# A change to a kernel

A Trainium2 kernel in Tile. Each change is traced through the code before it is run; then its result is given, and at the end why.

## The inputs

From the reference program:

~~~python
kernel_name = 'mk_adj_resnorm_d4_adj_256_c5a1b3'
~~~

The reference program's inputs, by name, type and shape:

~~~text
x: float32 [3327, 256]
adj: float32 [3327, 3327]
L0_gnn_W: float32 [256, 512]
L1_gnn_gcn_w: float32 [256, 256]
L1_gnn_gcn_b: float32 [256]
L1_gnn_ln_g: float32 [256]
L1_gnn_ln_b: float32 [256]
L1_gnn_w_in: float32 [256, 1024]
L1_gnn_conv_w: float32 [512, 4]
L1_gnn_conv_b: float32 [512]
L1_gnn_w_xp: float32 [512, 48]
L1_gnn_w_dt: float32 [16, 512]
L1_gnn_b_dt: float32 [512]
L1_gnn_A_log: float32 [512, 16]
L1_gnn_D_skip: float32 [512]
L1_gnn_w_out: float32 [512, 256]
L2_gnn_W: float32 [256, 256]
L2_gnn_attn_src: float32 [1, 256]
L2_gnn_attn_dst: float32 [1, 256]
L3_gnn_W1: float32 [64, 256]
L3_gnn_W2: float32 [64, 64]
L3_gnn_W3: float32 [64, 256]
L3_gnn_U1: float32 [2, 256, 256]
L3_gnn_U2: float32 [2, 256, 256]
L3_gnn_ln_g: float32 [256]
L3_gnn_ln_b: float32 [256]
~~~

## The kernel

This version passes the check below. Parts that the changes do not touch are left out, as marked.

~~~python
import math
from contextlib import ExitStack, nullcontext
import concourse.bass as bass
import concourse.tile as tile
from concourse import mybir
from concourse.masks import make_identity
from concourse._compat import with_exitstack
F32 = mybir.dt.float32
BF16 = mybir.dt.bfloat16
I32 = mybir.dt.int32
AF = mybir.ActivationFunctionType
ALU = mybir.AluOpType
AX = mybir.AxisListType
PSUM = bass.MemoryType.PSUM
DRAM = bass.MemoryType.DRAM
P = 128
D = 256
EPS = 1e-5
JH = 13
J0 = 4
JC = 9
JM = 3
TILE = 122
AHEAD = 96
SPLIT = 54
WC = 512
DI = 512
NG = DI // P
DS = 16
DTR = 16
DA = 64
BIG = 40.0
TOP_P = 0.9
NEG = -1e30
SEG = 128
RP0, RPT = 6, 6
UNDER = 24.0
HUGE = 1e38
J3 = 5
# ... lines 40 to 45 stand in the diff
    nc = tc.nc
    nt = -(-n // P)
    npad = nt * P
    nh = nt // 2
    consts = ctx.enter_context(tc.tile_pool(name="consts", bufs=1))
    keep = ctx.enter_context(tc.tile_pool(name="keep", bufs=1))
    small = ctx.enter_context(tc.tile_pool(name="small", bufs=4))
    ident = consts.tile([P, P], F32, name="ident")
    make_identity(nc, ident)
    eps_t = consts.tile([P, 1], F32, name="eps_t")
    nc.vector.memset(eps_t, EPS)
    rdeg = consts.tile([P, nt], F32, name="rdeg")
    X = keep.tile([P, nt, D], F32, name="X")
    F = keep.tile([P, nt, D + 1], F32, name="F")
# ... lines 60 to 71 left out
        nc.scalar.activation(std, var, AF.Sqrt, bias=eps_t)
# ... lines 73 to 85 left out
    def transposed(pool, psum, src, name):
        pt = psum.tile([P, D // P, P], F32, name="ps")
# ... lines 88 to 93 left out
        pa = psum.tile([P, 2, WC], F32, name="acc")
        own, mix = pa[:, 0, :], pa[:, 1, :]
        p1, p2, p5 = (own[:, k * (HD + 1):(k + 1) * (HD + 1)] for k in range(3))
        p3, p4, p6, p7 = (mix[:, k * HD:(k + 1) * HD] for k in range(4))
        for j0 in range(0, nh, JS):
            m = min(JS, nh - j0)
            at = atp.tile([P, 2, 2, JS, P], F32, name="at")
            for r in range(2):
                nc.sync.dma_start(at[:, r, :, :m, :], a["adjT"][2 * i + r].rearrange("p (h j) r -> p h j r", h=2)[:, :, j0:j0 + m, :])
            cb = cmb.tile([P, 3, JS, P], F32, name="cb")
# ... lines 104 to 119 left out
        acc = psum.tile([P, D], F32, name="acc")
        for j0 in range(0, nt, 4):
            m = min(4, nt - j0)
            pt = psum.tile([P, 4, P], F32, name="ps")
            for j in range(m):
                nc.tensor.transpose(pt[:, j, :], w[:, (j0 + j) * P:(j0 + j + 1) * P], ident)
            wt = pool.tile([P, 4, P], F32, name="wt", bufs=3)
# ... lines 127 to 131 left out
    wkq = [keep.tile([P, 2, 2 * DA], F32, name=f"wkq{h}") for h in range(2)]
# ... lines 133 to 138 left out
            pt = psum.tile([DA, P], F32, name="ps")
# ... lines 140 to 142 left out
            pw = psum.tile([P, DA], F32, name="ps")
# ... lines 144 to 146 left out
    with tc.tile_pool(name="l1b", bufs=1) as wpool, tc.tile_pool(name="l1at", bufs=2) as l1at:
        X0 = F[:, :, :D]
        with tc.tile_pool(name="l0", bufs=1) as pool, tc.tile_pool(name="l0w", bufs=2) as work, \
                tc.tile_pool(name="l0at", bufs=3) as atp, tc.tile_pool(name="l0c", bufs=2) as cmb, \
                tc.tile_pool(name="l0p", bufs=2, space=PSUM) as psum:
            xa = pool.tile([P, nt, D + 1], F32, name="xa")
# ... lines 153 to 163 left out
                    xt = work.tile([P, D // P, J0 * P], F32, name="xt")
# ... lines 165 to 206 left out
        with tc.tile_pool(name="l1aw", bufs=1) as cwork, tc.tile_pool(name="l1c", bufs=2) as ch, \
                tc.tile_pool(name="l1t", bufs=4) as tmp, tc.tile_pool(name="l1s", bufs=2) as work, \
                tc.tile_pool(name="l1y", bufs=1, space=PSUM) as ypsum, \
                tc.tile_pool(name="l1p", bufs=1, space=PSUM) as psum, \
                tc.tile_pool(name="l1a", bufs=2, space=PSUM) as apsum, \
                tc.tile_pool(name="l1d", bufs=1, space=DRAM) as l1d, \
                tc.tile_pool(name="l1q", bufs=1, space=PSUM) as cpsum:
# ... lines 214 to 221 left out
            rest, part = scratch()[:rows3, 0, :D], wpool.tile([rows3, D], BF16, name="part")
# ... lines 223 to 276 left out
                def __init__(self, engine):
                    self.engine = engine
                def __getattr__(self, name):
                    op = getattr(self.engine, name)
                    if not pinned:
                        return op
                    return lambda *x, **k: tc.keep_in_program_order(op(*x, **k))
# ... lines 284 to 300 left out
                    return psum.tile([P, WC], F32, name="ps")
                banks[c].append(banks[c].pop(0))
                x = banks[c][-1]
                return psum.tile([P, WC], F32, name="ps") if x == "ps" else ypsum.tile([P, DI], F32, name=x)
# ... lines 305 to 319 left out
                        cb = cpsum.tile([P, DI], F32, name="cb")
# ... lines 321 to 324 left out
                            at = l1at.tile([P, JC, P], F32, name="at")
# ... lines 326 to 353 left out
                    def turn(it=it, h=h):
                        c = next(x for x in range(nch) if it * P < ends[x])
                        i = it * P - starts[c]
                        if i == 0:
                            hTs[c] = ch.tile([P, D // P, WC], F32, name="hT", bufs=3)
                        pt = psum.tile([P, WC], F32, name="ps")
                        for k in range(2):
                            ten.transpose(pt[:, k * P:(k + 1) * P], h[:, k * P:(k + 1) * P], ident)
                        for k in range(2):
                            act.activation(hTs[c][:, k, i:i + P], pt[:, k * P:(k + 1) * P], AF.Identity,
                                                 scale=g1[:, k:k + 1], bias=b1[:, k:k + 1])
# ... lines 365 to 427 left out
                po = cpsum.tile([P, WC], F32, name="cb")
# ... lines 429 to 444 left out
                def __init__(self, c):
                    self.c, self.w = c, ends[c] - starts[c]
# ... lines 447 to 498 left out
                def finish(self):
                    c, w, e1 = self.c, self.w, self.e1
                    vec.tensor_sub(e1, e1, self.e)
                    vec.scalar_tensor_tensor(e1, self.v, 0.0, e1, op0=ALU.max, op1=ALU.add)
                    du = ch.tile([P, NG, WC], F32, name="du", bufs=1)[:, :, :w]
                    vec.tensor_mul(du, e1, us[c])
                    xs[c] = e1, du
# ... lines 506 to 513 left out
                ps = psum.tile([P, DI], F32, name="ps")
# ... lines 515 to 568 left out
                po = psum.tile([P, WC], F32, name="ps")[:, :D]
# ... lines 570 to 609 left out
            for k, (c, s) in enumerate(states):
# ... lines 611 to 703 left out
                part = min(q, max(0, SPLIT - 4 * m - duty(c, s) // 2)) if len(uses) > 1 else q
# ... lines 705 to 717 left out
            for i in range(m):
# ... lines 719 to 722 left out
                measured(mv, X[:, it, :])
# ... lines 724 to 726 left out
                act.activation(X[:, it, :], X[:, it, :], AF.Identity, scale=rs, bias=nb)
                ready = it + 1
                while valued < ready:
                    values(True)
            values(True)
    half = nt // 2 * P
    nseg = npad // SEG
    with tc.tile_pool(name="l3", bufs=1) as pool, tc.tile_pool(name="l3d", bufs=1, space=DRAM) as dram:
        kT = [pool.tile([2 * DA, half], F32, name=f"kT{p}") for p in range(2)]
        qd = [dram.tile([nt, 2 * DA, P], F32, name=f"qd{p}") for p in range(2)]
        mhalf = pool.tile([P, 1], F32, name="mhalf")
        nc.vector.memset(mhalf, -0.5)
# ... lines 739 to 748 stand in the diff
            nc.scalar.copy(q[query, :], ps[query, :])
            for x in (0, DA):
                nc.sync.dma_start(qd[p][it, x:x + DA, :], q[query, :])
        xf0 = F[:, nt - 1, :D]
        q0 = F[:, nt - 2, :P]
        def spread_first(acc, at_tile):
            for j0 in range(0, nt, JH):
                m = min(JH, nt - j0)
                at = at_tile()
                nc.sync.dma_start(at[:, :m, :], a["adjT"][0][:, j0:j0 + m, :])
                for j in range(m):
                    x = nc.tensor.matmul(acc, at[:, j, :], X[:, j0 + j, :],
                                         start=(j0 + j == 0), stop=(j0 + j == nt - 1))
                    if j0 + j == nt - 8:
                        yield x
            nc.gpsimd.tensor_scalar(xf0, X[:, 0, :], rdeg[:, 0:1], None, op0=ALU.mult)
            nc.vector.scalar_tensor_tensor(xf0, acc, rdeg[:, 0:1], xf0, op0=ALU.mult, op1=ALU.add)
            nc.sync.dma_start(q0, qd[0][0])
        def layer2_any():
            with tc.tile_pool(name="l2", bufs=1) as pool, tc.tile_pool(name="l2w", bufs=2) as work, \
                    tc.tile_pool(name="l2p", bufs=3, space=PSUM) as psum:
# ... lines 770 to 775 left out
                for it in range(nt):
                    xt = transposed(work, psum, X[:, it, :], "xt")
                    po = psum.tile([P, D], F32, name="acc")
# ... lines 779 to 781 left out
                    for k, v in enumerate((asr, ads)):
                        scr = work.tile([P, D], F32, name="scr")
                        nc.vector.scalar_tensor_tensor(scr, H[:, it, :], 1.0, v, op0=ALU.mult, op1=ALU.mult,
                                                       accum_out=col[:, it, k:k + 1])
                for j0 in range(0, nt, 4):
                    m = min(4, nt - j0)
                    pt = psum.tile([P, 4, P], F32, name="ps")
# ... lines 789 to 801 left out
                    neg = small.tile([P, 1], F32, name="neg")
# ... lines 803 to 823 left out
                    key_and_query(work, psum.tile([P, P], F32, name="ps"), 0, it, xt)
                halves = iter(ats)
                for _ in spread_first(psum.tile([P, D], F32, name="acc"), lambda: next(halves)):
                    pass
        with tc.tile_pool(name="l2c", bufs=1) as cpool:
# ... lines 829 to 832 left out
            with tc.tile_pool(name="l2a", bufs=1) as wpool, \
# ... lines 834 to 840 left out
                    pt = psum.tile([P, 4, P], F32, name="ps")
# ... lines 842 to 858 left out
                pm = psum.tile([2, P], F32, name="ps")
# ... lines 860 to 864 left out
                ps = psum.tile([1, 1], F32, name="ps")
# ... lines 866 to 874 left out
            def layer2():
                with tc.tile_pool(name="l2", bufs=1) as pool, tc.tile_pool(name="l2w", bufs=2) as work, \
                        tc.tile_pool(name="l2at", bufs=4) as atp, \
                        tc.tile_pool(name="l2p", bufs=3, space=PSUM) as psum:
                    def project(it):
                        xt = transposed(work, psum, X[:, it, :], "xt")
                        key_and_query(work, psum.tile([P, P], F32, name="ps"), 0, it, xt)
                    for it in range(nt):
                        acc = psum.tile([P, D + 1], F32, name="acc")
                        for j0 in range(0, nt, JH):
                            m = min(JH, nt - j0)
                            if it:
                                at = atp.tile([P, JH, P], F32, name="at")
                                nc.sync.dma_start(at[:, :m, :], a["adjT"][it][:, j0:j0 + m, :])
                            else:
                                at = ats[j0 // JH]
# ... lines 891 to 906 left out
                        nc.vector.tensor_add(o, o, X[:, it, :])
# ... lines 908 to 911 left out
                        nc.gpsimd.tensor_scalar(X[:, it, :], o, mv[:, 0:1], rs, op0=ALU.subtract, op1=ALU.mult)
                    spread = spread_first(psum.tile([P, D + 1], F32, name="acc")[:, :D],
                                          lambda: atp.tile([P, JH, P], F32, name="at"))
                    with tc.issue_after(next(spread).ins):
                        project(nt - 1)
                    for _ in spread:
                        pass
            with tc.If(nc.values_load(fit[0:1, 0:1]) > 0) as small_scores:
# ... lines 920 to 926 stand in the diff
        for k, x in enumerate((-0.5, -1.0, 0.3, 1.5)):
            nc.vector.memset(factors[:, k:k + 1], x)
        ones = pool.tile([P, 8 * max(RP0, RPT)], F32, name="ones")
        nc.vector.memset(ones, 1.0)
        count = pool.tile([P, 8], F32, name="count")
# ... lines 932 to 934 left out
        if npad > n:
            nc.vector.reduce_sum(valid, ident[:, P - (npad - n):], axis=AX.X)
# ... lines 937 to 939 left out
        Y = F[:, :, :D]
        G = pool.tile([P, nt, D], F32, name="G")
        tots, vs, kepts = ([pool.tile([P, nt], F32, name=f"{x}{p}") for p in range(2)] for x in ("tot", "v", "kept"))
        here = tc.keep_in_program_order
        def in_order(op):
            return lambda *x, **k: tc.keep_in_program_order(op(*x, **k))
        def scores(work, psum, p, q, e):
            copy = in_order(nc.scalar.copy) if p else nc.scalar.copy
            if npad > n:
                nc.gpsimd.memset(e[:, n:], NEG)
            halves = e.rearrange("p (h c) -> p h c", h=2)
# ... lines 951 to 962 stand in the diff
                    copy(halves[:, :, c0:c0 + ws[0]], pl[:, :, :ws[0]])
                else:
# ... lines 965 to 970 stand in the diff
                m = min(J3, nt - j0)
                at = atp.tile([P, J3, P], F32, name="at")
                nc.sync.dma_start(at[:, :m, :], a["adjT"][it][:, j0:j0 + m, :])
                for j in range(m):
                    nc.tensor.matmul(acc, at[:, j, :], rhs[:, j0 + j, :],
                                     start=(j0 + j == 0), stop=(j0 + j == nt - 1))
                    if (j0 + j) % each == each - 1 or j0 + j == nt - 1:
                        yield None
            yield acc
        def diffused(work, atp, psum, p, it, out, each=J3):
            rd = rdeg[:, it:it + 1]
            t = work.tile([P, D], F32, name="t")
            nc.gpsimd.tensor_scalar(t, (Y if p else X)[:, it, :], rd, None, op0=ALU.mult)
            if p:
                s = work.tile([P, D], F32, name="s")
                nc.sync.dma_start(s, sd[it])
                nc.gpsimd.tensor_tensor(t, t, s, op=ALU.add)
            for acc in aggregated(atp, psum, it, Y if p else X, each):
                if acc is None:
                    yield
            d = work.tile([P, D], F32, name="xf", bufs=DL + 3)
            nc.vector.scalar_tensor_tensor(d, acc, rd, t, op0=ALU.mult, op1=ALU.add)
            out.append(d)
        def attended(work, psum, e, rhs, tp=2, copy=nc.scalar.copy):
            acc = psum.tile([P, D], F32, name="acc")
            for j0 in range(0, nt, 4):
                m = min(4, nt - j0)
                pt = psum.tile([P, 4, P], F32, name="tp", bufs=tp)
                for j in range(m):
                    nc.tensor.transpose(pt[:, j, :], e[:, (j0 + j) * P:(j0 + j + 1) * P], ident)
                wt = work.tile([P, 4, P], F32, name="wt", bufs=3)
                copy(wt[:, :m, :], pt[:, :m, :])
                for j in range(m):
                    nc.tensor.matmul(acc, wt[:, j, :], rhs[:, j0 + j, :],
                                     start=(j0 + j == 0), stop=(j0 + j == nt - 1))
                yield None
            yield acc
        def last_of(steps):
            *_, x = steps
# ... lines 1010 to 1016 stand in the diff
            top = work.tile([P, 8 * rounds], F32, name="top")
# ... lines 1018 to 1052 stand in the diff
            def t(name):
                return t1(sm, name)
# ... lines 1055 to 1061 stand in the diff
            here(nc.scalar.activation(e, e, AF.Exp, bias=neg[:, 1:2], accum_out=total))
            yield
            lim = t("lim")
            nc.gpsimd.tensor_scalar(lim, total, -TOP_P, None, op0=ALU.mult)
            c1 = t("c1")
            nc.vector.reciprocal(c1, root)
            nc.vector.tensor_mul(c1, c1, total)
# ... lines 1069 to 1071 left out
            yield
            here(nc.scalar.activation(junk, e, AF.Relu, bias=nc1, accum_out=f1))
            yield
            here(nc.scalar.activation(junk, e, AF.Sign, bias=c1, scale=-1.0, accum_out=sg))
            yield
            nc.vector.tensor_scalar(k1, sg, -0.5, npad / 2, op0=ALU.mult, op1=ALU.add)
# ... lines 1078 to 1095 left out
            s, dm, ends, same = t("s"), t("dm"), t1(sm, "ends", 2), t("same")
# ... lines 1097 to 1101 left out
            here(nc.scalar.activation(junk, e, AF.Relu, bias=nc2, accum_out=f2))
            yield
            here(nc.scalar.activation(junk, e, AF.Sign, bias=c2, scale=-1.0, accum_out=sg))
            yield
            nc.vector.tensor_scalar(k2, sg, -0.5, npad / 2, op0=ALU.mult, op1=ALU.add)
            nc.vector.scalar_tensor_tensor(m2, k2, c2, f2, op0=ALU.mult, op1=ALU.add)
            nc.vector.reciprocal(s, s)
            nc.vector.tensor_sub(dm, m1, m2)
            nc.vector.tensor_mul(s, s, dm)
            nc.vector.tensor_scalar(s, s, ends[:, 0:1], ends[:, 1:2], op0=ALU.max, op1=ALU.min)
            nc.vector.reciprocal(s, s)
            c3 = t("c3")
            nc.vector.scalar_tensor_tensor(c3, c2, UNDER, m2, op0=ALU.mult, op1=ALU.add)
            nc.vector.tensor_scalar(c3, c3, lim, s, op0=ALU.add, op1=ALU.mult)
            nc.vector.scalar_tensor_tensor(c3, c3, c2, big, op0=ALU.add, op1=ALU.max)
            rest, base = t("rest"), t("base")
# ... lines 1118 to 1124 stand in the diff
                yield
                segment_tops(cand[:, h * half // SEG * 8:], z, half // SEG)
                yield
            nc.gpsimd.tensor_scalar(base, base, rest, total, op0=ALU.add, op1=ALU.subtract)
            nc.gpsimd.tensor_scalar(rest, big, 1.0, base, op0=ALU.is_lt, op1=ALU.mult)
            base = rest
            top = ranked(work, cand, RPT)
            cs = crossing(work, v, top, base, lim, ALU.subtract, ALU.is_le)
            yield
            r = t1(sm, "r", 2)
            nc.vector.tensor_add(cs, cs, top)
            nc.vector.tensor_scalar(top, top, v, None, op0=ALU.is_equal)
            nc.vector.scalar_tensor_tensor(cs, cs, lim, top, op0=ALU.is_le, op1=ALU.mult, accum_out=r[:, 1:])
            upper = cand[:, half // SEG * 8:]
            nc.vector.tensor_scalar(upper, upper, v, 0.0, op0=ALU.is_equal, op1=ALU.add, accum_out=r[:, :1])
            nc.vector.tensor_sub(r[:, :1], r[:, 1:], r[:, :1])
            drops = sm.tile([P, 2, 8], F32, name="drop")
            nc.vector.tensor_tensor(drops, count[:, None, :].to_broadcast([P, 2, 8]),
                                    r[:, :, None].to_broadcast([P, 2, 8]), op=ALU.is_ge)
            nc.vector.tensor_scalar(drops, drops, -HUGE, v, op0=ALU.mult, op1=ALU.add)
            sums = t1(sm, "sums", 2)
            for i, c in enumerate((0, half)):
                drop = drops[:, i, :]
                part = e[:, c:c + half]
                with tc.issue_after(bound[0].ins):
                    nc.vector.match_replace(part[:, ::-1], drop, part[:, ::-1], 0.0)
                if halves:
                    nc.vector.scalar_tensor_tensor(part, part, v, part, op0=ALU.is_ge, op1=ALU.mult,
                                                   accum_out=sums[:, i:i + 1])
            yield
            if halves:
                nc.vector.tensor_add(kept, sums[:, :1], sums[:, 1:])
            else:
                nc.vector.scalar_tensor_tensor(e, e, v, e, op0=ALU.is_ge, op1=ALU.mult, accum_out=kept)
# ... lines 1159 to 1194 stand in the diff
            h = work.tile([P, D], F32, name="h")
            nc.vector.scalar_tensor_tensor(h, acc, f, xf, op0=ALU.mult, op1=ALU.add)
            xb = work.tile([P, D], F32, name="t")
            nc.gpsimd.tensor_tensor(xb, X[:, it, :], b3, op=ALU.add)
            mv = small.tile([P, 2], F32, name="mv")
            stats(mv, h)
            rs = small.tile([P, 1], F32, name="rs")
            power(rs, mv)
            yield
            nc.gpsimd.tensor_scalar(h, h, mv[:, 0:1], rs, op0=ALU.subtract, op1=ALU.mult)
            nc.gpsimd.tensor_tensor(h, h, g3, op=ALU.mult)
            nc.gpsimd.tensor_tensor(h, h, xb, op=ALU.add)
            yield
            mv = small.tile([P, 2], F32, name="mv")
            stats(mv, h, here)
            rs = small.tile([P, 1], F32, name="rs")
            power(rs, mv)
            yield
            nb = small.tile([P, 1], F32, name="nb")
            nc.gpsimd.tensor_scalar(nb, mv[:, 0:1], rs, -1.0, op0=ALU.mult, op1=ALU.mult)
            here(nc.scalar.activation(h, h, AF.Identity, scale=rs, bias=nb))
            m = min(P, n - it * P)
            nc.sync.dma_start(out[it * P:it * P + m, :], h[:m, :])
            yield
        def unresolved(sm, psum, p):
            tol = 4e-6
            tot, v, kept = tots[p], vs[p], kepts[p]
            a, f1, f2 = (sm.tile([P, nt], F32, name=x, bufs=1) for x in ("fa", "f1", "f2"))
            nc.vector.scalar_tensor_tensor(a, tot, -TOP_P, kept, op0=ALU.mult, op1=ALU.add)
            nc.vector.scalar_tensor_tensor(f1, tot, tol, a, op0=ALU.mult, op1=ALU.add)
            nc.vector.tensor_scalar(f1, f1, 0.0, None, op0=ALU.is_ge)
            nc.vector.tensor_sub(a, a, v)
            nc.vector.scalar_tensor_tensor(f2, tot, -tol, a, op0=ALU.mult, op1=ALU.add)
# ... lines 1228 to 1234 stand in the diff
            nc.vector.reduce_sum(fl[:, nt:], pf, axis=AX.X)
            return fl
        def both(*parts):
# ... lines 1238 to 1245 stand in the diff
                    nc.sync.dma_start(q, qd[p][t])
                else:
                    q = q0
                es[t] = work.tile([P, npad], F32, name="e", bufs=4)
# ... lines 1250 to 1282 stand in the diff
                    def search(t):
                        if 0 <= t < nt:
# ... lines 1285 to 1295 stand in the diff
                        for _ in range(products * len(more)):
                            next(spread, None)
                        if pair:
                            next(logits, None)
                        next(values, None)
# ... lines 1301 to 1303 left out
                    next(result, None)
# ... lines 1305 to 1307 left out
                    next(logits, None)
                    next(result, None)
                    for _ in range(3 * len(more)):
# ... lines 1311 to 1313 left out
                    next(values, None)
                    search(i)
                    next(result, None)
                    slot(3, i + 1, True)
                    slot(3, i + 1, True)
                    for _ in result:
                        pass
                    both(logits)
                    search(i)
                    slot(5, i + 2)
                    search(i + 1)
                    search(i)
                    slot(5, i + 1)
                    slot(4, i + 1)
                    both(spread)
# ... lines 1329 to 1335 stand in the diff
            fi1 = pool.tile([1, nt + 1], I32, name="fi1")
            nc.vector.tensor_copy(fi0, fl0)
            nc.vector.tensor_scalar_add(fl, fl, fl0[:, nt:])
            nc.vector.tensor_copy(fi1, fl)
        def top_p(work, sm, pw, e, total):
            lim = limit(sm, total)
            junk = work.tile([P, n], BF16, name="junk", bufs=1)
            c, d, mass = (t1(sm, x) for x in ("c", "d", "mass"))
            nc.vector.memset(c, 2.0 ** -7)
            def over():
                nc.vector.scalar_tensor_tensor(junk, e, c, e, op0=ALU.is_ge, op1=ALU.mult, accum_out=mass)
            for step in (8, 4, 2, 1):
                over()
                hi, lo = (2.0 ** (step // 2), 2.0 ** -(step // 2)) if step > 1 else (1.0, 0.5)
                nc.vector.tensor_scalar(d, mass, lim, hi - lo, op0=ALU.is_ge, op1=ALU.mult)
# ... lines 1351 to 1368 left out
            kept = t1(sm, "kept")
            nc.vector.scalar_tensor_tensor(e, e, 1.0, r, op0=ALU.mult, op1=ALU.mult, accum_out=kept)
            return kept
        def again(p, it):
            with tc.tile_pool(name="l3w", bufs=2) as work, tc.tile_pool(name="l3s", bufs=1) as sm, \
                    tc.tile_pool(name="l3at", bufs=2) as atp, tc.tile_pool(name="l3p", bufs=2, space=PSUM) as psum:
# ... lines 1375 to 1403 left out
    nt = -(-n // P)
    npad = nt * P
# ... lines 1406 to 1451 left out
~~~

## The check

Each version is built for the chip and then run in the instruction-level simulator with its race detector on. The run must end, and the outputs must be finite and agree with the reference within bounds. A version can fail by a data race, a semaphore race, a deadlock, NaN or inf, wrong values, a read of memory that it has not written, or a refusal by the build. The simulator fills memory that was never written with NaN and refuses most reads of bytes that still belong to an earlier tile. Tile gives a tile its slot at its first write; tiles of one tag take their slots in the order in which the code first writes them, while other ready work may be reordered; a deadlock over slots is found when the kernel is built.

## Change 1, to the kernel above

~~~diff
--- before.py
+++ after.py
@@ -40,6 +40,7 @@
 DL = 1
 HD = D // 2
 JS = 5
+JQ = 2
 KC = 416
 @with_exitstack
 def gnn_kernel(ctx: ExitStack, tc: tile.TileContext, n: int, a: dict, out: bass.AP):
@@ -739,10 +740,20 @@
         def power(rs, mv):
             nc.gpsimd.tensor_scalar(rs, mv[:, 1:2], EPS, None, op0=ALU.add)
             nc.gpsimd.tensor_tensor(rs, rs, mhalf, op=ALU.pow)
+        fixed = False
+        class Fixed:
+            def __init__(self, engine):
+                self.engine = engine
+            def __getattr__(self, name):
+                op = getattr(self.engine, name)
+                if not fixed:
+                    return op
+                return lambda *x, **k: tc.keep_in_program_order(op(*x, **k))
+        tensor, vector = Fixed(nc.tensor), Fixed(nc.vector)
         def key_and_query(work, ps, p, it, xt):
             h, j = divmod(it * P, half)
             for k in range(2):
-                nc.tensor.matmul(ps, wkq[h][:, k, :], xt[:, k, :], start=(k == 0), stop=(k == 1))
+                tensor.matmul(ps, wkq[h][:, k, :], xt[:, k, :], start=(k == 0), stop=(k == 1))
             key, query = (slice(x * DA, (x + 1) * DA) for x in (h, 1 - h))
             nc.scalar.copy(kT[p][key, j:j + P], ps[key, :])
             q = work.tile([2 * DA, P], F32, name="q")
@@ -920,7 +931,7 @@
                 layer2()
             with small_scores.Else():
                 layer2_any()
-        sd = dram.tile([nt, P, D], F32, name="sd")
+        sd, gd = (dram.tile([nt, P, D], F32, name=x) for x in ("sd", "gd"))
         u1, u2 = (load(pool, x) for x in ("U1", "U2"))
         g3, b3 = (load_row(pool, x) for x in ("ln3_g", "ln3_b"))
         factors = pool.tile([P, 4], F32, name="factors")
@@ -951,12 +962,11 @@
             for c0 in range(0, half, KC):
                 pl = psum.tile([P, 2, 512], F32, name="sc", bufs=1)
                 ws = [min(KC, n - c0 - h * half) for h in range(2)]
-                with tc.high_priority() if not p else nullcontext():
-                    for h, w in enumerate(ws):
-                        k = slice(h * DA, (h + 1) * DA)
-                        mm = nc.tensor.matmul(pl[:, h, :w], q[k, :], kT[p][k, c0:c0 + w], start=True, stop=True)
-                        if p:
-                            here(mm)
+                for h, w in enumerate(ws):
+                    k = slice(h * DA, (h + 1) * DA)
+                    mm = tensor.matmul(pl[:, h, :w], q[k, :], kT[p][k, c0:c0 + w], start=True, stop=True)
+                    if p:
+                        here(mm)
                 if p:
                     yield
                 if ws[0] == ws[1]:
@@ -965,6 +975,105 @@
                     for h, w in enumerate(ws):
                         copy(halves[:, h, c0:c0 + w], pl[:, h, :w])
                 yield
+        def products(pa, y, w, b):
+            own, mix = pa[:, 0, :], pa[:, 1, :]
+            a11, a12, s1, a22, s2, s3, s4 = w
+            b11, b21, b22, t1, t2, t3, t4 = b
+            for k, (acc, x, v) in enumerate(((own[:, :HD], a11, b11), (own[:, HD:D], a12, b21), (own[:, D:D + HD], s1, t1),
+                                             (mix[:, :HD], s4, b22), (mix[:, HD:D], a22, t4),
+                                             (mix[:, D:D + HD], s2, t2), (mix[:, D + HD:], s3, t3))):
+                tensor.matmul(acc, x, v[:, y, :], start=(y == 0 and k in (0, 3)), stop=(y == nh - 1 and k in (2, 6)))
+        def combined(a11, a12, a21, a22, s2, s3, s4):
+            vector.tensor_sub(s3, a11, a21)
+            vector.tensor_add(a21, a21, a22)
+            vector.tensor_sub(s2, a21, a11)
+            vector.tensor_sub(s4, a12, s2)
+            return a11, a12, a21, a22, s2, s3, s4
+        def assembled(work, pa):
+            own, mix = pa[:, 0, :], pa[:, 1, :]
+            c = work.tile([P, 2, D], F32, name="c")
+            u = work.tile([P, 2, HD], F32, name="u", bufs=1)
+            u0, u1 = u[:, 0, :], u[:, 1, :]
+            vector.tensor_copy(u0, own[:, :HD])
+            vector.tensor_add(c[:, 0, :HD], own[:, HD:D], u0)
+            vector.tensor_add(u0, mix[:, D:D + HD], u0)
+            vector.tensor_add(u1, mix[:, D + HD:], u0)
+            vector.tensor_add(u0, own[:, D:D + HD], u0)
+            vector.tensor_add(c[:, 0, HD:], mix[:, :HD], u0)
+            vector.tensor_sub(c[:, 1, :HD], u1, mix[:, HD:D])
+            vector.tensor_add(c[:, 1, HD:], own[:, D:D + HD], u1)
+            return c
+        def blocks(x, t):
+            b11, b12, b21, b22 = (x[:, h * nh:(h + 1) * nh, k * HD:(k + 1) * HD] for h in range(2) for k in range(2))
+            t1, t2, t3, t4 = t
+            vector.tensor_sub(t1, b12, b11)
+            vector.tensor_sub(t2, b22, t1)
+            vector.tensor_sub(t3, b22, b12)
+            vector.tensor_sub(t4, t2, b21)
+            return b11, b21, b22, t1, t2, t3, t4
+        def own_part(it):
+            nc.gpsimd.tensor_scalar(F[:, it, :D], X[:, it, :], rdeg[:, it:it + 1], None, op0=ALU.mult)
+        def with_own(c, it, out):
+            vector.scalar_tensor_tensor(F[:, it, :D], c, rdeg[:, it:it + 1], F[:, it, :D], op0=ALU.mult, op1=ALU.add)
+            out.append(F[:, it, :D])
+        def diffused_first(quads, psum, it, out):
+            own_part(it)
+            acc = psum.tile([P, 2, 512], F32, name="acc")[:, 0, :D]
+            for j0 in range(0, nt, 4 * JQ):
+                m = min(4 * JQ, nt - j0)
+                at = quads.tile([P, 4 * JQ, P], F32, name="at", bufs=3)
+                nc.sync.dma_start(at[:, :m, :], a["adjT"][it][:, j0:j0 + m, :])
+                for j in range(m):
+                    tensor.matmul(acc, at[:, j, :], X[:, j0 + j, :], start=(j0 + j == 0), stop=(j0 + j == nt - 1))
+                yield
+            with_own(acc, it, out)
+        def diffused_pair(quads, psum, i, b, out):
+            def part(j0):
+                m = min(JQ, nh - j0)
+                at = quads.tile([P, 4 * JQ, P], F32, name="at", bufs=3).rearrange("p (r h j) k -> p r h j k", r=2, h=2)
+                for r in range(2):
+                    nc.sync.dma_start(at[:, r, :, :m, :], a["adjT"][2 * i + r].rearrange("p (h j) r -> p h j r", h=2)[:, :, j0:j0 + m, :])
+                cb = quads.tile([P, 3, JQ, P], F32, name="cb", bufs=2)
+                return combined(*(at[:, r, h, :m, :] for r in range(2) for h in range(2)), *(cb[:, k, :m, :] for k in range(3)))
+            for r in range(2):
+                own_part(2 * i + r)
+            pa = psum.tile([P, 2, 512], F32, name="acc")
+            ahead = part(0)
+            for j0 in range(0, nh, JQ):
+                w, ahead = ahead, part(j0 + JQ) if j0 + JQ < nh else None
+                for j in range(min(JQ, nh - j0)):
+                    products(pa, j0 + j, [x[:, j, :] for x in w], b)
+                    yield
+            c = assembled(quads, pa)
+            for r in range(2):
+                with_own(c[:, r, :], 2 * i + r, out)
+        def attended_pair(quads, psum, es, b):
+            pa = psum.tile([P, 2, 512], F32, name="acc")
+            wts, ws = [], []
+            def turn(j):
+                pt = psum.tile([P, 4, P], F32, name="tp")
+                for r, e in enumerate(es):
+                    for h in range(2):
+                        tensor.transpose(pt[:, 2 * r + h, :], e[:, (h * nh + j) * P:(h * nh + j + 1) * P], ident)
+                wts.append(quads.tile([P, 4, P], F32, name="wt", bufs=4))
+                nc.scalar.copy(wts[-1], pt)
+            def mix():
+                wt = wts.pop(0)
+                sw = quads.tile([P, 3, P], F32, name="sw", bufs=3)
+                ws.append(combined(*(wt[:, k, :] for k in range(4)), *(sw[:, k, :] for k in range(3))))
+            for j in range(3):
+                turn(j)
+            for j in range(2):
+                mix()
+            yield None
+            for j in range(nh):
+                if j + 3 < nh:
+                    turn(j + 3)
+                if wts:
+                    mix()
+                products(pa, j, ws.pop(0), b)
+                yield None
+            yield assembled(quads, pa)
         def aggregated(atp, psum, it, rhs, each=J3):
             acc = psum.tile([P, D], F32, name="acc")
             for j0 in range(0, nt, J3):
@@ -1010,7 +1119,7 @@
             return x
         def segment_tops(cand, z, m=nseg):
             for s in range(m):
-                nc.vector.max(cand[:, s * 8:(s + 1) * 8], z[:, s * SEG:(s + 1) * SEG])
+                vector.max(cand[:, s * 8:(s + 1) * 8], z[:, s * SEG:(s + 1) * SEG])
         def candidates(work):
             return work.tile([P, nseg * 8], F32, name="cand")
         def ranked(work, cand, rounds):
@@ -1018,35 +1127,52 @@
             rest = work.tile([P, nseg * 8], F32, name="rest", bufs=1)
             for r in range(rounds):
                 left = rest if r else cand
-                nc.vector.max(top[:, r * 8:(r + 1) * 8], left)
+                vector.max(top[:, r * 8:(r + 1) * 8], left)
                 if r + 1 < rounds:
-                    nc.vector.match_replace(rest, top[:, r * 8:(r + 1) * 8], left, NEG)
+                    vector.match_replace(rest, top[:, r * 8:(r + 1) * 8], left, NEG)
             return top
         def crossing(work, v, top, base, lim, add=ALU.add, reached=ALU.is_ge):
             k = top.shape[1]
             cs = work.tile([P, k], F32, name="cs", bufs=1)
-            nc.vector.tensor_tensor_scan(cs, ones[:, :k], top, initial=base, op0=ALU.mult, op1=add)
+            vector.tensor_tensor_scan(cs, ones[:, :k], top, initial=base, op0=ALU.mult, op1=add)
             over = work.tile([P, k], F32, name="over", bufs=1)
-            nc.vector.scalar_tensor_tensor(over, cs, lim, top, op0=reached, op1=ALU.mult)
-            nc.vector.reduce_max(v, over, axis=AX.X)
+            vector.scalar_tensor_tensor(over, cs, lim, top, op0=reached, op1=ALU.mult)
+            vector.reduce_max(v, over, axis=AX.X)
             return cs
         def t1(sm, name, w=1):
             return sm.tile([P, w], F32, name=name)
         def limit(sm, total):
             lim = t1(sm, "lim")
-            nc.vector.tensor_scalar_mul(lim, total, TOP_P)
+            vector.tensor_scalar_mul(lim, total, TOP_P)
             return lim
         def search_short(work, sm, e, total, v, kept):
             cand = candidates(work)
-            segment_tops(cand, e)
-            top = ranked(work, cand, RP0)
+            for k in range(nseg):
+                vector.max(cand[:, k * 8:(k + 1) * 8], e[:, k * SEG:(k + 1) * SEG])
+                if k % 5 == 4 and k + 1 < nseg - 1:
+                    yield
+            yield
+            top = work.tile([P, 8 * RP0], F32, name="top")
+            rest = work.tile([P, nseg * 8], F32, name="rest", bufs=1)
             neg = t1(sm, "neg")
-            nc.vector.tensor_scalar_mul(neg, top[:, 0:1], -1.0)
-            nc.scalar.activation(e, e, AF.Exp, bias=neg, accum_out=total)
+            for r in range(RP0):
+                left = rest if r else cand
+                vector.max(top[:, r * 8:(r + 1) * 8], left)
+                if r == 0:
+                    vector.tensor_scalar_mul(neg, top[:, 0:1], -1.0)
+                    nc.scalar.activation(e, e, AF.Exp, bias=neg, accum_out=total)
+                if r + 1 < RP0:
+                    vector.match_replace(rest, top[:, r * 8:(r + 1) * 8], left, NEG)
+                yield
             nc.scalar.activation(top, top, AF.Exp, bias=neg)
             crossing(work, v, top, 0.0, limit(sm, total))
-            nc.vector.scalar_tensor_tensor(e, e, v, e, op0=ALU.is_ge, op1=ALU.mult, accum_out=kept)
-            yield
+            yield
+            sums = t1(sm, "sums", 2)
+            for h in range(2):
+                part = e[:, h * half:(h + 1) * half]
+                vector.scalar_tensor_tensor(part, part, v, part, op0=ALU.is_ge, op1=ALU.mult, accum_out=sums[:, h:h + 1])
+                yield
+            vector.tensor_add(kept, sums[:, :1], sums[:, 1:])
         junks = [None]
         bound = [None]
         def search_long(work, sm, e, total, v, kept, halves=False):
@@ -1055,7 +1181,7 @@
             m8, neg, root = t1(sm, "m8", 8), t1(sm, "neg", 2), t("root")
             nc.vector.max(m8, e[:, :KC])
             nc.gpsimd.tensor_scalar(neg, factors[:, :2], m8[:, 0:1], None, op0=ALU.mult)
-            junk = junks[0] = junks[0] or work.tile([P, npad], BF16, name="junk", bufs=1)
+            junk = junks[0] = junks[0] or lone.tile([P, npad], BF16, name="junk", bufs=1)
             yield
             here(nc.scalar.activation(junk, e, AF.Exp, bias=neg[:, 0:1], scale=0.5, accum_out=root))
             yield
@@ -1118,7 +1244,7 @@
             cand = candidates(work)
             for h, r in enumerate((rest, base)):
                 part = e[:, h * half:(h + 1) * half]
-                z = work.tile([P, half], F32, name="z", bufs=1)
+                z = lone.tile([P, half], F32, name="z", bufs=1)
                 x = nc.vector.scalar_tensor_tensor(z, part, c3, part, op0=ALU.is_lt, op1=ALU.mult, accum_out=r)
                 if h:
                     here(x)
@@ -1159,36 +1285,39 @@
             yield
         def normalizer(sm, kept, total):
             f = t1(sm, "f")
-            nc.vector.scalar_tensor_tensor(f, total, 1e-12, kept, op0=ALU.mult, op1=ALU.max)
-            nc.vector.reciprocal(f, f)
+            vector.scalar_tensor_tensor(f, total, 1e-12, kept, op0=ALU.mult, op1=ALU.max)
+            vector.reciprocal(f, f)
             return f
-        def first(work, psum, it, acc, f, xf):
-            xa = work.tile([P, D], F32, name="h")
+        def first(work, psum, it, acc, f, xf, tag="pj"):
+            xa = acc if tag == "tp" else work.tile([P, D], F32, name="h")
             nc.scalar.mul(xa, acc, f)
             yield
-            pt = psum.tile([P, 4, P], F32, name="pj")
+            pt = psum.tile([P, 4, P], F32, name=tag)
             for i, v in enumerate((xf, xa)):
                 for k in range(2):
-                    nc.tensor.transpose(pt[:, 2 * i + k, :], v[:, k * P:(k + 1) * P], ident)
+                    tensor.transpose(pt[:, 2 * i + k, :], v[:, k * P:(k + 1) * P], ident)
             xt = work.tile([P, 4, P], F32, name="xt", bufs=1)
-            nc.vector.tensor_copy(xt, pt)
-            yield
-            ps = psum.tile([P, 2, D], F32, name="pj")
-            pg = psum.tile([P, 2, D], F32, name="pj")
+            vector.tensor_copy(xt, pt)
+            yield
+            ps = psum.tile([P, 4, P], F32, name=tag).rearrange("p (k x) d -> p k (x d)", k=2)
             for k in range(4):
-                mm = nc.tensor.matmul(ps[:, 0, :], xt[:, k, :], (u1 if k < 2 else u2)[:, 0, k % 2, :],
-                                      start=(k == 0), stop=(k == 3))
-                if k == 0:
-                    tc.keep_in_program_order(mm)
+                tensor.matmul(ps[:, 0, :], xt[:, k, :], (u1 if k < 2 else u2)[:, 0, k % 2, :], start=(k == 0), stop=(k == 3))
             for k in range(2):
-                nc.tensor.matmul(ps[:, 1, :], xt[:, k, :], u1[:, 1, k, :], start=(k == 0), stop=(k == 1))
-            for k in range(2):
-                nc.tensor.matmul(pg[:, 0, :], xt[:, 2 + k, :], u2[:, 1, k, :], start=(k == 0), stop=(k == 1))
+                tensor.matmul(ps[:, 1, :], xt[:, k, :], u1[:, 1, k, :], start=(k == 0), stop=(k == 1))
             s = work.tile([P, D], F32, name="s")
-            nc.vector.tensor_add(s, ps[:, 0, :], X[:, it, :])
+            vector.tensor_add(s, ps[:, 0, :], X[:, it, :])
             nc.sync.dma_start(sd[it], s)
             nc.scalar.copy(Y[:, it, :], ps[:, 1, :])
-            nc.scalar.copy(G[:, it, :], pg[:, 0, :])
+            yield
+            pg = psum.tile([P, 4, P], F32, name=tag).rearrange("p (k x) d -> p k (x d)", k=2)
+            for k in range(2):
+                tensor.matmul(pg[:, 0, :], xt[:, 2 + k, :], u2[:, 1, k, :], start=(k == 0), stop=(k == 1))
+            if tag == "pj":
+                nc.scalar.copy(G[:, it, :], pg[:, 0, :])
+            else:
+                g = work.tile([P, D], F32, name="g")
+                nc.scalar.copy(g, pg[:, 0, :])
+                nc.sync.dma_start(gd[it], g)
             key_and_query(work, pg[:, 1, :P], 1, it, xt[:, 2:, :])
             yield
         def second(work, psum, it, acc, f, xf):
@@ -1228,7 +1357,7 @@
             nc.vector.scalar_tensor_tensor(f1, f2, 0.0, f1, op0=ALU.is_lt, op1=ALU.mult)
             nc.vector.tensor_scalar(f1, f1, -1.0, 1.0, op0=ALU.mult, op1=ALU.add)
             nc.vector.tensor_mul(f1[:, nt - 1:], f1[:, nt - 1:], valid)
-            pf = psum.tile([1, nt], F32, name="acc")
+            pf = psum.tile([P, 4, P], F32, name="tp")[:1, 0, :nt]
             nc.tensor.matmul(pf, ones[:, 0:1], f1, start=True, stop=True)
             fl = pool.tile([1, nt + 1], F32, name=f"fl{p}")
             nc.vector.tensor_copy(fl[:, :nt], pf)
@@ -1238,8 +1367,7 @@
             parts = list(parts)
             while parts:
                 parts = [x for x in parts if next(x, parts) is not parts]
-        with tc.tile_pool(name="l3w", bufs=2) as work, tc.tile_pool(name="l3s", bufs=4) as sm, \
-                tc.tile_pool(name="l3at", bufs=3) as atp:
+        with tc.tile_pool(name="l3w", bufs=2) as work, tc.tile_pool(name="l3s", bufs=4) as sm:
             def start(p, t, es, searches, search):
                 if p or t:
                     q = work.tile([2 * DA, P], F32, name="q")
@@ -1250,33 +1378,76 @@
                 searches[t] = search(work, sm, es[t], *(x[p][:, t:t + 1] for x in (tots, vs, kepts)),
                                      **({"halves": True} if p and t == nt - 1 else {}))
                 return scores(work, psum, p, q, es[t])
-            with tc.tile_pool(name="l3p", bufs=2, space=PSUM) as psum:
-                es, searches, xfs, todo = {}, {}, [xf0], None
-                for i in range(-1, nt):
-                    parts = []
-                    if i + 1 < nt:
-                        parts.append(start(0, i + 1, es, searches, search_short))
-                    more = range(len(xfs), min(nt, i + DL + 2))
-                    for j in more[:1]:
-                        parts.append(diffused(work, atp, psum, 0, j, xfs))
-                    both(*parts)
-                    if todo is not None:
-                        next(todo)
-                    if i + 1 < nt:
-                        next(searches[i + 1])
-                    for j in more[1:]:
-                        both(diffused(work, atp, psum, 0, j, xfs))
-                    if i >= 0:
-                        f = normalizer(sm, kepts[0][:, i:i + 1], tots[0][:, i:i + 1])
-                        values = attended(work, psum, es[i], X)
+            with tc.tile_pool(name="l3p", bufs=2, space=PSUM) as psum, tc.tile_pool(name="l3a", bufs=1) as quads:
+                fixed = True
+                es, searches, xfs, todo, queue = {}, {}, [xf0], [], []
+                flat = G.rearrange("p t d -> p (t d)")
+                b = blocks(X, [flat[:, k * nh * HD:(k + 1) * nh * HD].rearrange("p (t d) -> p t d", t=nh) for k in range(4)])
+                def look():
+                    while queue and next(queue[0], queue) is queue:
+                        queue.pop(0)
+                def finish():
+                    while queue:
+                        look()
+                def logits(t):
+                    return start(0, t, es, searches, search_short) if t < nt else iter(())
+                def stage(spread, steps, groups, ends):
+                    for k in range(steps):
+                        next(spread, None)
+                        if k % 2:
+                            next(ends, None)
+                        else:
+                            next(groups, None)
+                        look()
+                    for _ in groups:
+                        pass
+                    for _ in ends:
+                        pass
+                for _ in logits(0):
+                    pass
+                queue.append(searches[0])
+                x = diffused_first(quads, psum, 1, xfs)
+                for _ in x:
+                    look()
+                for _ in logits(1):
+                    look()
+                finish()
+                queue.append(searches[1])
+                for i in range(nh):
+                    spread = diffused_pair(quads, psum, i + 1, b, xfs) if i + 1 < nh else iter(())
+                    ends = todo or [iter(()), iter(())]
+                    stage(spread, 7, logits(2 * i + 2), ends[0])
+                    finish()
+                    if i + 1 < nh:
+                        queue.append(searches[2 * i + 2])
+                    values = attended_pair(quads, psum, (es[2 * i], es[2 * i + 1]), b)
+                    for _ in range(8):
                         next(values)
-                        if todo is not None:
-                            next(todo)
-                        todo = first(work, psum, i, last_of(values), f, xfs[i])
-                        next(todo)
-                both(todo)
+                        look()
+                    stage(spread, 6, logits(2 * i + 3), ends[1])
+                    for _ in spread:
+                        pass
+                    finish()
+                    if i + 1 < nh:
+                        queue.append(searches[2 * i + 3])
+                    for _ in range(6):
+                        next(values)
+                        look()
+                    c = next(values)
+                    todo = []
+                    for r in range(2):
+                        it = 2 * i + r
+                        f = normalizer(sm, kepts[0][:, it:it + 1], tots[0][:, it:it + 1])
+                        todo.append(first(quads, psum, it, c[:, r, :], f, xfs[it], "tp"))
+                        next(todo[r])
+                for x in todo:
+                    both(x)
                 fl0 = unresolved(sm, psum, 0)
-            with tc.tile_pool(name="l3q", bufs=3, space=PSUM) as psum:
+                fixed = False
+            for x in (slice(0, JH), slice(JH, nt)):
+                nc.sync.dma_start(G[:, x, :], gd[x].rearrange("t p d -> p t d"))
+            with tc.tile_pool(name="l3q", bufs=3, space=PSUM) as psum, tc.tile_pool(name="l3at", bufs=3) as atp, \
+                    tc.tile_pool(name="l3b", bufs=2) as lone:
                 es, searches, xfs = {}, {}, []
                 result = iter(())
                 for i in range(-2, nt + 1):
@@ -1285,11 +1456,11 @@
                             next(searches[t])
                     values, logits, spread = iter(()), iter(()), iter(())
                     if 0 < i:
-                        values = attended(work, psum, es[i - 1], G, 3, in_order(nc.scalar.copy))
+                        values = attended(lone, psum, es[i - 1], G, 3, in_order(nc.scalar.copy))
                     if i + 2 < nt:
                         logits = start(1, i + 2, es, searches, search_long)
                     more = range(len(xfs), min(nt, i + DL + 1))
-                    spread = (x for j in more for x in diffused(work, atp, psum, 1, j, xfs, 1))
+                    spread = (x for j in more for x in diffused(lone, atp, psum, 1, j, xfs, 1))
                     def slot(products, looks, pair=False):
                         if pair:
                             next(logits, None)
@@ -1329,7 +1500,7 @@
                     search(i)
                     if 0 < i:
                         f = normalizer(sm, kepts[1][:, i - 1:i], tots[1][:, i - 1:i])
-                        result = second(work, psum, i - 1, next(values), f, xfs[i - 1])
+                        result = second(lone, psum, i - 1, next(values), f, xfs[i - 1])
                 both(result)
                 fl = unresolved(sm, psum, 1)
             fi0 = pool.tile([1, nt + 1], I32, name="fi0")
~~~

### Trace

1. The diff, hunk by hunk.
 - `JQ = 2` is added.
 - A `Fixed` wrapper gives `tensor` and `vector`; `key_and_query` uses `tensor`.
 - A DRAM tile `gd` joins `sd`.
 - `scores` loses `high_priority`.
 - New seven-product functions appear: `products`, `combined`, `assembled`, `blocks`, `own_part`, `with_own`, `diffused_first`, `diffused_pair`, `attended_pair`.
 - `search_short` is split by yields, with `sums`.
 - `junk` and `z` move to `lone`.
 - `first` takes `tag` and reuses `ps`/`pg`.
 - `unresolved` takes its PSUM tile from tag `tp`.
 - The pass-0 loop is rewritten with pool `quads`, and `G` is loaded from `gd`. Pass 1 uses `lone`.

2. Sizes. `half/KC` and the 13-wide split `slice(0, JH), slice(JH, nt)` fit nt = 26, nh = 13, half = 1664 = 4·416, npad = 3328. The inputs list gives x as [3327, 256], so n = 3327 and these numbers follow.

3. Is the algebra right? `combined` leaves S3 = a11−a21, S1 = a21+a22 in place, S2 = S1−a11, S4 = a12−S2, and returns a11, a12, S1, a22, S2, S3, S4, the order `products` unpacks. `blocks` gives T1 = b12−b11, T2 = b22−T1, T3 = b22−b12, T4 = T2−b21. The products are P1 = a11·b11, P2 = a12·b21, P5 = S1·T1 in `own`, and P3 = S4·b22, P4 = a22·T4, P6 = S2·T2, P7 = S3·T3 in `mix`. `assembled` forms C11 = P1+P2, U2 = P1+P6, U3 = U2+P7, U4 = U2+P5, C12 = U4+P3, C21 = U3−P4, C22 = U3+P5. This is Winograd's form, each column slice matching. Each vector op there has one PSUM input, the other being `u0` or `u1`, which respects the one-PSUM-input limit of the Trainium skill's PSUM page.

4. Do the groups sharing a bank clear each other? `start=(y == 0 and k in (0, 3))` sets `first_mm` once per bank. The PSUM page says the other columns then find clear bits and overwrite. That needs the k = 0 matmul before k = 1, and k = 3 before k = 4. `fixed = True` stands before the loop, so `tensor.matmul` goes through `keep_in_program_order`. `fixed` is a variable of the same function, seen by the method at call time. Closed.

5. PSUM banks in `l3p` (bufs 2): `sc` 2 banks × 1, `acc` [P,2,512] 2 × 2 = 4, `tp` 1 × 2 = 2; total 8. `pj` is not used there, and `pf` now rides on `tp`. In `l3q` the count is `sc` 2, `acc` 3, `tp` 3 = 8, with `pf` in `tp`, whose default bufs there is also 3. Both fit exactly.

6. Trips of `attended_pair`. Three `turn`s and two `mix`es precede the first yield. At j = 0, `turn(3)` makes wt 0..3 live (bufs 4), `mix` makes sw 0..2 live (bufs 3), and `products(0)` pops one. At j = 6, wt 6..9 and sw 6..8 are live. At j = 10 no turn runs and `mix` makes index 12; at j = 11 `wts` is empty. Mixes total 2 + 11 = 13. Yields: 1 + 13, then the result. The loop takes 8 + 6 = 14, then `c = next(values)` is the result.

7. Trips of `diffused_pair`: 13 product yields. `stage` takes 7 and 6, and `for _ in spread` runs `assembled`. Parts at 0, 2, ..., 12, the last with m = 1. Two `cb` and at most two live `at` fit bufs 2 and 3.

8. Can bufs = 1 of `c` deadlock? The attended `c` is held by `todo` into the next iteration. There `ends[0]` is exhausted by stage one and `ends[1]` by stage two, both before `for _ in spread` writes the next `c`. The transposes reading the old one are earlier in PE order than the last products that the new write needs. `u`, `xt`, `s`, `g`, `q` are used by one `first` at a time, since `todo[0]` ends before `todo[1]` resumes.

9. `acc` slots: spread(i), attended(i), spread(i+1) alternate over two. spread(i) is read out by `assembled` before spread(i+1) starts in trace order, and likewise attended. With PE and vector both kept in trace order, each wait points backwards.

10. `e` has 4 slots: rows 2i, 2i+1 in use, 2i+2 and 2i+3 being filled. e(2i+4) is first written after `attended_pair(i)` has traced its last transpose. `search_short` for 2i+1 is drained by `finish()` before `attended_pair` is created, so masked values are read. `queue` receives a search only after its logits stage is complete.

11. F now serves three uses. xf0 sits in `F[:, nt - 1, :D]` and q0 in `F[:, nt - 2, :P]`. Does `own_part(24)` or `own_part(25)` destroy them early? That happens at i = 11; q0 is read in `logits(0)` and xf0 by `first(0)`, finished at i = 1. Y aliases F: `first` writes `Y[:, it, :]` after the transposes of `xf` in the same row, a tracked write after read. For it = 0, the row F[:,0] holds no pending xf. Closed.

12. G holds the four T blocks in pass 0: 4·13·128 = 6656 = 26·256 elements, exact. With tag `tp`, `first` does not write G but `gd[it]`. After the loop, two DMAs load `gd` into G; tile tracking orders them behind the 26 stores and the T reads. Every row is written, 0..25. The `again` body is partly left out; its default tag `pj` still writes G after that.

13. `first` in PSUM: `ps[:, 1, :]` starts after `ps[:, 0, :]` has completed its group, so clearing bits loses nothing. `pg[:, 1, :P]` the same; the ACT read of pg[:, 0] and that PE write lie in one tile and bank, which the tracker serialises.

14. `search_short` order: `neg` comes from the first `vector.max` of `top`, exp on e follows all segment maxima, and `match_replace` works on `cand`/`rest`. The masks run over two halves of 1664 and sum into `sums`, both columns written before `tensor_add`.

15. SBUF: `quads` is at 12288, cb 6144, wt 8192, sw 4608, c 2048, u 1024, xt 2048, s 1024, g 1024, q 512 = 38912 bytes. The removed tiles (xf 4096, t, s and h 2048 each, wt 6144, xt 2048, junk 6656, z 6656, at 7680) total 39424. Pass 1 uses 29696 in `lone` plus 7680, less again. The peak does not grow.

16. Weighing. No fault is found. The riskiest access is the multi-group accumulation of `products` in shared banks, closed by the fixed order and the single start per bank; next is the Y/F alias, closed by the transposes preceding the copy. What remains is unseen behaviour of the builder. The forecast is a pass.

Verdict before the run: it passes the check (chance of passing: 80 in 100).

### Result

The version passed the check.

## Why change 1 passed

A near version deadlocked:

~~~text
DeadlockException: Deadlock detected!
Tile q_22938 (needed by I-22939, InstDMACopy from kernel.py::1374) is waiting for a slot of tag 'q' (without tag= or offset=, a tile's tag is its name) of pool 'l3w' (bufs=2); all of that tag's slots are held by q_22786, q_22814.
Tile e_23419 (needed by I-23436, InstMemset from kernel.py::960) is waiting for a slot of tag 'e' (without tag= or offset=, a tile's tag is its name) of pool 'l3w' (bufs=4); all of that tag's slots are held by e_22788, e_22816, e_22940, e_23141.
[cut]
~~~

From that version to this one:

~~~diff
--- before.py
+++ after.py
@@ -1441,5 +1441,6 @@
                         todo.append(first(quads, psum, it, c[:, r, :], f, xfs[it], "tp"))
                         next(todo[r])
-                both(*todo)
+                for x in todo:
+                    both(x)
                 fl0 = unresolved(sm, psum, 0)
                 fixed = False
~~~

The easiest place to break is `first`, which holds one `xt` in `quads` (`bufs=1`) from `vector.tensor_copy(xt, pt)` to its last `pg` matmul and `key_and_query`, while `fixed` keeps PE and vector in program order. The passing version closes this with `for x in todo:` / `both(x)`: the first row's `xt` is finished before the second row's is written. In mid-loop, `stage` drains `ends[0]` and `ends[1]` one after the other.

The near version's `both(*todo)` interleaves the last two rows. The second row's `xt` copy then needs the first row's slot, which is freed only after that row's `pg` matmuls. By the rotation of `both`, the second row's `ps` matmuls come before those `pg` matmuls in PE order, and they read the second `xt`. That is a cycle.

The printed tiles are `q` and `e` of `l3w`. Likely they are pass-1 tiles in `start`, stuck because the last rows never write `kT[1]`; the `xt` waiter would be in the cut part. The message does not name `xt`.

The deciding rule is from the code and Tile's slot order: a `bufs=1` tile must not be released by work that fixed order puts behind its next user.

The trace in hindsight. The forecast was right. Step 8 decided it: "`todo[0]` ends before `todo[1]` resumes" names the protection that the near version lacks, though step 16 ranked the bank accumulation as riskiest instead. False words in step 8: "`u`, `xt`, `s`, `g`, `q` are used by one `first` at a time"; `u` is a tile of `assembled`, and `first` never touches it.

Step 12's remark on `again` rests on left-out lines. The recounted sums (38912, 39424, 29696, 8 banks, 13 mixes) stand. The pass settles the simulator's view of the shared-bank groups and the Y/F alias; a chip was not run.

To carry over. When generators on engines held in program order share a `bufs=1` tile, check whether any interleaving puts the second user's reads ahead of the first user's last reads, the drain after the loop included.
